# Fused gated block, feed-forward, three attention stages and two mixture-of-experts layers

A Trainium2 kernel in raw Bass, and a series of changes to it. Each change is traced through the code, then its result is given.

The kernel pushes 16 sequences of 128 tokens through named stages (ctx, sio, ffn, three attention stages, two expert layers), mostly as loops over two pairs of four-sequence blocks. The tensor engine fills PSUM banks `T`, `U`, `A` and `Bk`; the scalar and vector engines read them into SBUF, Pool splits `f` into bf16 parts and does statistics, and the sync queue moves scratch data. Many shared buffers are `Handoff` rings, each with a `filled` and a `freed` semaphore: a fill waits for `freed` to reach `at(stage, k)`, which is base + k + 1, and the ring's depth stands in `freed` as starting credit. `release` raises `filled` when an instruction completes, waits for that count on the same queue, and only then raises the `freed` semaphores of what it read. `ssq_done` counts completed sum-of-squares instructions, whose unused outputs go to `junk` slices laid over `cmp1` and `cmp2`.

## The inputs

The reference program's inputs, by name, type and shape:

~~~text
x: float32 [16, 128, 128]
ctx_1024: float32 [16, 128, 128]
mask_Bx1xS2_if1: int32 [16, 1, 128]
mask_Bx1xSxS2_if1: int32 [16, 1, 128, 128]
L0_attn_w_ln_z: float32 [128, 128]
L0_attn_b_ln_z: float32 [128]
L0_attn_w_dt: float32 [128, 128]
L0_attn_b_dt: float32 [128]
L0_attn_w_y: float32 [128, 128]
L0_attn_b_y: float32 [128]
L0_attn_w_yact: float32 [128, 128]
L0_attn_b_yact: float32 [128]
L0_attn_h0: float32 [128]
L0_attn_w_fc: float32 [512, 128]
L0_attn_b_fc: float32 [512]
L0_attn_w_fcact: float32 [512, 128]
L0_attn_b_fcact: float32 [512]
L0_attn_w_out: float32 [128, 512]
L0_attn_b_out: float32 [128]
L0_attn_g_sio: float32 [128]
L0_attn_g_ffn: float32 [128]
L0_xattn_Wq: float32 [128, 128]
L0_xattn_bq: float32 [128]
L0_xattn_Wk: float32 [128, 128]
L0_xattn_bk: float32 [128]
L0_xattn_Wv: float32 [128, 128]
L0_xattn_bv: float32 [128]
L0_xattn_Wo: float32 [128, 128]
L0_xattn_bo: float32 [128]
L0_ffn_shared_gate: float32 [256, 128]
L0_ffn_shared_up: float32 [256, 128]
L0_ffn_shared_down: float32 [128, 256]
L0_ffn_gate_w: float32 [8, 128, 256]
L0_ffn_up_w: float32 [8, 128, 256]
L0_ffn_down_w: float32 [8, 256, 128]
L0_ffn_router_w: float32 [8, 128]
L0_ffn_routing_bias: float32 [8]
L1_attn_Wq: float32 [128, 128]
L1_attn_bq: float32 [128]
L1_attn_Wk: float32 [128, 128]
L1_attn_bk: float32 [128]
L1_attn_Wv: float32 [128, 128]
L1_attn_bv: float32 [128]
L1_attn_Wo: float32 [128, 128]
L1_attn_bo: float32 [128]
L1_xattn_Wv: float32 [128, 128]
L1_xattn_Wk: float32 [128, 128]
L1_xattn_Wq: float32 [128, 128]
L1_xattn_Wo: float32 [128, 128]
L1_xattn_bo: float32 [128]
L1_ffn_waff: float32 [8, 128]
L1_ffn_W1: float32 [8, 128, 512]
L1_ffn_b1: float32 [8, 512]
L1_ffn_W2: float32 [8, 512, 128]
L1_ffn_b2: float32 [8, 128]
L1_ffn_affinity_threshold: float32 []
~~~

## The kernel

This version passes the check below. Parts that the changes do not touch are left out, as marked.

~~~python
import concourse.bass as bass
from concourse import mybir
from contextlib import ExitStack, contextmanager
B, S, D, H = 16, 128, 128, 16
DH = D // H
NBLK = 4
GB = B // NBLK
BT = GB * S
NPAIR = NBLK // 2
NSTEP = 8
SB = B // NSTEP
ST = SB * S
FF0, I0, E0, TOPK = 512, 256, 8, 2
FF1, E1 = 512, 8
CAP_S, MIN_CAP = 256, 4
NTOP = 24
NPART = 3
ROW_M = NPART * NPART * DH
ROW_MASK = ROW_M + 2
NEG = -1.0e30
SCALE = float(DH) ** -0.5
LN_EPS, RMS_EPS = 1e-5, 1e-6
VC = DH + 1
STAGES = ["ctx", "sio", "ffn", "qp0", "ac0", "po0", "moe0", "qp1", "ac1", "po1", "qp2", "ac2", "po2",
          "aff", "route", "moe1"]
COLS = ["b_z", "b_dt", "b_y", "b_ya", "h0", "g_sio", "g_ffn", "b_out", "bq0", "bq0s", "bk0", "bk0s", "bo0",
# ... lines 27 to 34 left out
    def at(self, stage, k):
        return self.base[stage] + k + 1
    def freed_at(self, stage, k):
        return self.base[stage] + k + 1 + self.depth
    def slot(self, stage, k):
        return (self.base[stage] + k) % self.depth
class Chain:
    def __init__(self, eng, sem, settled=None):
        self.eng, self.sem, self.base, self.k, self.settled = eng, sem, 0, 0, settled
    def settle(self):
        self.eng.sem_inc(self.settled, 1)
    def release(self, ins, filled, value, *freed):
        ins.then_inc(filled, 1)
        self.eng.wait_ge(filled, value)
        for r in freed:
            self.eng.sem_inc(r, 1)
# ... lines 51 to 57 left out
    def loop(self, count, per):
        start = self.base + self.k
        with self.eng.Fori(0, count) as i:
            self.base, self.k = i * per + start, 0
            yield i
            assert self.k == per, (self.k, per)
        self.base, self.k = start + count * per, 0
def program(nc, t):
    f32, bf16, i32 = mybir.dt.float32, mybir.dt.bfloat16, mybir.dt.int32
    ALU, ACT, AX = mybir.AluOpType, mybir.ActivationFunctionType, mybir.AxisListType
    with ExitStack() as ctx:
        def sb(name, shape, dt=f32):
            return ctx.enter_context(nc.sbuf_tensor(name, shape, dt))
        def sem(name):
            return ctx.enter_context(nc.semaphore(name))
        q_scr = nc.dram_tensor("q_scr", (3, NSTEP, NPART, D, ST), bf16, kind="Internal").ap()
        k_scr = nc.dram_tensor("k_scr", (3, NSTEP, NPART, D, ST), bf16, kind="Internal").ap()
        keymask_scr = nc.dram_tensor("keymask_scr", (B, S), bf16, kind="Internal").ap()
        disp_scr = nc.dram_tensor("disp_scr", (E1 * B, S), bf16, kind="Internal").ap()
# ... lines 77 to 91 left out
        head_cols = sb("head_cols", [128, 15 * H])
        rev = sb("rev", [128, E1])
        ones = sb("ones", [128, 128])
        halves = sb("halves", [128, 2, 4 * B])
        eps_tile = sb("eps_tile", [128, GB]); inv_d = sb("inv_d", [128, GB])
        keymask = sb("keymask", [B, S], bf16)
        bn = sb("bn", [128, GB, 6]); mv_b = sb("mv_b", [128, GB, 2]); mv = sb("mv", [128, B, 2]); rstd = sb("rstd", [128, B])
        rr = sb("rr", [128, B]); r2 = sb("r2", [128, B]); ssq = sb("ssq", [128, B])
        ps_a = sb("ps_a", [128, GB]); ps_b = sb("ps_b", [128, GB])
        xn_tm = sb("xn_tm", [128, 2, GB, D]); nT = sb("nT", [128, 2, BT])
        wa = sb("wa", [128, 2, 2 * BT]); wb = sb("wb", [128, 2, 2 * BT])
        f = sb("f", [128, 6, BT])
        parts = sb("parts", [128, 2, NPART, BT], bf16)
        oT = sb("oT", [128, 2, BT])
        stack = sb("stack", [128, 4, H * ST], bf16)
        qst = [stack[:, s, :].rearrange("p (h t) -> p h t", h=H) for s in (0, 1)]
        kst = [stack[:, s, :].rearrange("p (h t) -> p h t", h=H) for s in (2, 3)]
        v0x = sb("v0x", [128, B, H, VC]); v2x = sb("v2x", [128, B, H, VC])
        vx = [v0x, v0x, v2x]
        attnT = y_tok
        negm = sb("negm", [128, H, SB]); mp = sb("mp", [128, 2, H, SB], bf16); mT = sb("mT", [64, S], bf16)
        rec = sb("rec", [128, H]); o_tok = sb("o_tok", [128, 2, H, DH])
        qn = sb("qn", [128, S]); top8 = sb("top8", [128, 8]); selT = sb("selT", [128, B, H])
        sel = sb("sel", [128, S])
        rl = sb("rl", [128, GB, E0]); pr = sb("pr", [128, GB, E0]); rk = sb("rk", [128, GB, E0])
        cmp1 = sb("cmp1", [128, GB * E0, E0]); cmp2 = sb("cmp2", [128, GB * E0, E0])
        junk = [c.rearrange("p a b -> p (a b)")[:, k * D:(k + 1) * D] for c in (cmp1[:, :, :], cmp2[:, :, :]) for k in (0, 1)]
        wsum = sb("wsum", [128, GB]); wr = sb("wr", [128, 2, GB, E0])
        num = sb("num", [128, B, E1]); aff = sb("aff", [128, B, E1]); oh = sb("oh", [128, B, E1])
        a1 = sb("a1", [128, B, E1]); wn = sb("wn", [128, E1]); own = sb("own", [128, B]); mx = sb("mx", [128, B])
        xnorm = sb("xnorm", [128, B]); asum = sb("asum", [128, 1]); capv = sb("capv", [128, 1])
        negthr = sb("negthr", [128, 1]); rank = sb("rank", [128, B])
        affT = sel; ohT = sb("ohT", [128, S]); dT = sb("dT", [128, S], bf16)
        b2s = qn
        mask_i = wa[:, :, :].rearrange("p a n -> p (a n)").bitcast(i32).rearrange("p (b s) -> p b s", b=B)
        km_i = wb[0:B, 0, 0:S].bitcast(i32)
        aff_rows = wa[:, :, :].rearrange("p a n -> p (a n)").rearrange("p (b s) -> p b s", b=B)
        f_v = [f[:, k, :] for k in range(6)]
        ps = ctx.enter_context(nc.psum_tensor("ps", [128, 8, 512], f32))
        T, U = ps[:, 0, :], ps[:, 1, :]
        A = [ps[:, 2, :], ps[:, 3, :]]
        Bk = [ps[:, 4:6, :], ps[:, 6:8, :]]
        BF = [b.rearrange("p a n -> p (a n)") for b in Bk]
        hT = Handoff(sem, "bankT", 1, dict(ctx=4, sio=8, ffn=8, qp0=4, ac0=24, po0=4, moe0=4, qp1=8, ac1=24,
                                            po1=4, qp2=4, ac2=24, po2=4, aff=4, route=3))
        hU = Handoff(sem, "bankU", 1, dict(ctx=4, sio=4, ac0=16, moe0=4, qp1=2, ac1=16, ac2=16, aff=4, route=3))
        hA = Handoff(sem, "bankA", 2, dict(ctx=8, sio=4, ffn=4, ac0=64, moe0=36, qp1=4, ac1=64, ac2=64, moe1=4))
        hB = Handoff(sem, "bankB", 2, dict(ctx=4, sio=4, ffn=16, qp0=4, ac0=32, po0=4, moe0=72, qp1=4, ac1=32,
                                           po1=4, qp2=4, ac2=32, po2=4, route=2, moe1=64))
# ... lines 141 to 170 left out
        def blk(tile, b, n=GB):
            return tile[:, bass.ts(b, n), :]
        STAT = {s: 4 * k for k, s in enumerate(["sio", "qp0", "moe0", "qp1", "qp2", "aff"])}
        W_LOADS = 16 * (len(w) + 4)
        block = ctx.enter_context(nc.Block())
        @block.sync
        def _(sp):
# ... lines 178 to 224 left out
            def store_m(a, n, slot):
                sp.wait_ge(m_ready, n + (NSTEP * a + 1))
                for k in range(2):
                    sp.dma_start(stack[ROW_M + k:ROW_M + k + 1, slot, :], mT[k * H * SB:(k + 1) * H * SB, :])\
                      .then_inc(m_stored, 16)
# ... lines 230 to 239 left out
            TENSOR = 16 * NSTEP
# ... lines 241 to 247 left out
            sp.wait_ge(dT_ready, 1)
            sp.dma_start(disp_scr, dT[:, :]).then_inc(disp_stored, 16)
            sp.wait_ge(disp_stored, 16)
            for e in range(E1):
# ... lines 252 to 259 left out
        def _(g):
            chain = Chain(g, pool_chain, pool_settled)
            def link(ins):
                chain(ins, settle=True)
# ... lines 264 to 313 left out
            def split_stage(stage, tensors):
                per = len(tensors)
                with chain.loop(NPAIR, 2 * (3 * per + sum(tensors))) as i:
                    for p in range(2):
                        for q, rope in enumerate(tensors):
                            k = per * p + q
                            g.wait_ge(hFV.filled, hFV.at(stage, i * (2 * per) + k))
                            chain.settle()
                            v, r = f[:, 2 * hFV.slot(stage, k), :], f[:, 2 * hFV.slot(stage, k) + 1, :]
# ... lines 323 to 345 left out
            with chain.loop(NBLK, 4) as b:
# ... lines 347 to 349 left out
                link(g.tensor_tensor(blk(x_tok, b), blk(x_tok, b), blk(y_tok, b), ALU.add))
                g.wait_ge(ssq_done, b * GB + GB)
                chain.settle()
                link(g.tensor_tensor(ps_b[:, :], ssq[:, q4], inv_d[:, :], ALU.mult))
# ... lines 354 to 372 left out
            g.tensor_tensor(wn[:, :], wn[:, :], halves[:, 1, 0:E1], ALU.pow).then_inc(wn_ready, 1)
            g.wait_ge(ssq_done, 2 * B)
            g.tensor_tensor(xnorm[:, :], ssq[:, :], halves[:, 1, 0:B], ALU.pow).then_inc(xnorm_ready, 1)
        @block.scalar
        def _(act):
# ... lines 378 to 383 left out
            act.dma_start(km_i, t["maskk"].rearrange("b o k -> (b o) k")).then_inc(masks_loaded, 16)
            act.wait_ge(consts_ready, 2)
            act.wait_ge(w_loaded, W_LOADS)
            def transposed(stage, i, k, p, scale=None, xn_freed=True):
                act.wait_ge(hT.filled, hT.at(stage, k))
                if xn_freed:
                    act.sem_inc(hXN.freed, 1)
                act.wait_ge(hNT.freed, hNT.at(stage, i * 2 + p))
                ins = (act.activation(nT[:, p, :], T, ACT.Copy) if scale is None
                       else act.activation(nT[:, p, :], T, ACT.Identity, scale=scale))
                link.release(ins, hNT.filled, hNT.at(stage, i * 2 + p), hT.freed)
            with link.loop(NPAIR, 0) as i:
                for p in range(2):
                    transposed("ctx", i, i * 2 + p, p)
                for p in range(2):
# ... lines 399 to 404 left out
                    k = i * 4 + (2 * p + 1)
                    act.wait_ge(hFV.filled, hFV.at("ctx", i * 4 + 2 * p))
                    act.wait_ge(hFV.freed, hFV.at("ctx", k))
                    link.release(act.activation(f[:, 2 * hFV.slot("ctx", 1), :], U, ACT.Copy),
                                 hFV.filled, hFV.at("ctx", k), hU.freed)
            with link.loop(NPAIR, 0) as i:
# ... lines 411 to 418 left out
                    act.activation(wa[:, p, BT:], Bk[p][:, 1, :], ACT.Sigmoid, bias=col["b_dt"])
                    act.activation(wb[:, p, 0:BT], Bk[p][:, 1, :], ACT.Sigmoid, bias=negbdt[:, :], scale=-1.0)\
                       .then_inc(hB.freed, 1)
                    act.wait_ge(hA.filled, hA.at("sio", n))
                    act.sem_inc(hNT.freed, 1)
                    link.release(act.activation(wb[:, p, BT:], A[p], ACT.Silu, bias=col["b_ya"]),
                                 hWB.filled, hWB.at("sio", n), hWA.filled, hA.freed)
                for p in range(2):
                    act.wait_ge(x1_done, i * 2 + (p + 1))
                    for j in range(GB):
                        tok = bass.ds(i * 8 + (4 * p + j), 1)
                        act.activation(junk[j], y_tok[:, tok, :].rearrange("p o d -> p (o d)"), ACT.Square,
                                       accum_out=ssq[:, tok]).then_inc(ssq_done, 1)
                    act.wait_ge(ssq_done, i * 8 + (4 * p + 4))
            with link.loop(NPAIR, 0) as i:
                for p in range(2):
                    transposed("ffn", i, i * 4 + p, p, scale=col["g_ffn"])
                for p in range(2):
                    for c in range(4):
                        k = 4 * p + c
                        act.wait_ge(hB.filled, hB.at("ffn", i * 8 + k))
                        if c == 3:
                            act.sem_inc(hNT.freed, 1)
                        act.wait_ge(hWA.freed, hWA.at("ffn", i * 8 + k))
                        act.activation(wa[:, k % 2, 0:BT], Bk[k % 2][:, 1, :], ACT.Silu, bias=col["b_fa%d" % c])\
                           .then_inc(hWA.filled, 1)
                    act.wait_ge(hA.filled, hA.at("ffn", i * 2 + p))
                    act.sem_inc(hWB.freed, 1)
                    act.wait_ge(hOT.freed, hOT.at("ffn", i * 2 + p))
                    link.release(act.activation(oT[:, p, :], A[p], ACT.Identity, bias=col["b_out"]),
                                 hOT.filled, hOT.at("ffn", i * 2 + p), hA.freed)
            def query_stage(a):
                stage = "qp%d" % a
                with link.loop(NPAIR, 0) as i:
                    for p in range(2):
                        transposed(stage, i, i * (4 if a == 1 else 2) + p, p)
                    for p in range(2):
                        n = i * 2 + p
                        if a == 0:
                            continue
                        act.wait_ge(hB.filled, hB.at(stage, n))
                        if a == 1:
                            for q, bias in enumerate(("bq1", "bk1")):
                                k = i * 4 + (2 * p + q)
                                act.wait_ge(hFV.freed, hFV.at(stage, k))
                                act.activation(f[:, 2 * hFV.slot(stage, q), :], Bk[p][:, q, :], ACT.Identity,
                                               bias=col[bias]).then_inc(hFV.filled, 1)
                            act.wait_ge(hF45.freed, hF45.at(stage, n))
                            link.release(act.activation(f[:, 4 + p, :], Bk[p][:, 0, :], ACT.Abs, bias=col["bq1"]),
                                         hF45.filled, hF45.at(stage, n), hB.freed)
                        else:
                            act.sem_inc(hNT.freed, 1)
                            act.wait_ge(hFV.freed, hFV.at(stage, n))
                            link.release(act.activation(f[:, 2 * hFV.slot(stage, p), :], Bk[p][:, 0, :], ACT.Copy),
                                         hFV.filled, hFV.at(stage, n), hB.freed)
            def attention(a):
                stage = "ac%d" % a
                def exps(n, u):
                    act.wait_ge(hB.filled, hB.at(stage, n * 4 + u))
                    if u == 3:
                        act.sem_inc(stack_freed, 1)
                    act.wait_ge(hWA.freed, hWA.at(stage, n * 4 + u))
                    link.release(act.activation(wa[:, u % 2, :], BF[u % 2], ACT.Exp, scale=SCALE),
                                 hWA.filled, hWA.at(stage, n * 4 + u), hB.freed)
                def store_o(n, j):
                    k = n * 3 + (1 + 2 * j)
                    if last[0]:
                        k = 22 + j
                    act.wait_ge(hT.filled, hT.at(stage, k))
                    act.sem_inc(hO.freed, 1)
                    link.release(act.activation(attnT[:, bass.ds(n * 2 + j, 1), :].rearrange("p o t -> p (o t)"),
                                                T[:, 0:S], ACT.Copy),
                                 attnT_done, n * 2 + (B * a + j + 1), hT.freed)
                last = [False]
                def step(n, p, is_last=False):
                    last[0] = is_last
                    for op, u in STEP:
                        if op == "B":
                            exps(n, u)
                        elif op == "O":
                            store_o(n, u)
                with link.loop(NSTEP // 2 - 1, 0) as i:
                    for p in range(2):
                        step(i * 2 + p, p)
                step(NSTEP - 2, 0)
                step(NSTEP - 1, 1, True)
            def output_stage(a):
                stage = "po%d" % a
                with link.loop(NPAIR, 0) as i:
                    for p in range(2):
                        n = i * 2 + p
                        act.wait_ge(hB.filled, hB.at(stage, n))
                        act.wait_ge(hOT.freed, hOT.at(stage, n))
                        link.release(act.activation(oT[:, p, :], Bk[p][:, 0, :], ACT.Identity, bias=col["bo%d" % a]),
                                     hOT.filled, hOT.at(stage, n), hB.freed)
# ... lines 514 to 516 left out
            with link.loop(NPAIR, 0) as i:
# ... lines 518 to 522 left out
                for p in range(2):
                    for e in range(E0 + 1):
                        k = i * 18 + (9 * p + e)
                        s = (p + e) % 2
                        act.wait_ge(hB.filled, hB.at("moe0", k * 2))
                        act.wait_ge(hWA.freed, hWA.at("moe0", k))
                        link.release(act.activation(wa[:, s, :], BF[0], ACT.Silu),
                                     hWA.filled, hWA.at("moe0", k), hB.freed)
            query_stage(1)
            attention(1)
            output_stage(1)
            query_stage(2)
            attention(2)
            output_stage(2)
            act.activation(a1[:, 0, :], w["waff"][:, :], ACT.Square).then_inc(waff_sq, 1)
            with link.loop(NPAIR, 0) as i:
                for p in range(2):
                    act.wait_ge(hXN.filled, hXN.at("aff", i * 2 + p))
                    act.wait_ge(ssq_done, i * 8 + (B + 4 * p))
                    for j in range(GB):
                        tok = bass.ds(i * 8 + (4 * p + j), 1)
                        act.activation(junk[j], xn_tm[:, p, j, :], ACT.Square,
                                       accum_out=ssq[:, tok]).then_inc(ssq_done, 1)
                    act.wait_ge(ssq_done, i * 8 + (B + 4 * p + 4))
                    act.wait_ge(hT.filled, hT.at("aff", i * 2 + p))
                    act.sem_inc(hXN.freed, 1)
                    act.activation(attnT[:, bass.ts(i * 2 + p, GB), :].rearrange("p b t -> p (b t)"), T, ACT.Copy)
                    act.wait_ge(hNT.freed, hNT.at("aff", i * 2 + p))
                    link.release(act.activation(nT[:, p, :], T, ACT.Copy),
                                 hNT.filled, hNT.at("aff", i * 2 + p), hT.freed)
            act.wait_ge(route_pe, 2)
            act.activation(capv[:, :], U[:, 0:1], ACT.Sigmoid, bias=negthr[:, :], scale=1.0 / (B * S * E1))\
# ... lines 555 to 572 left out
        def _(v):
# ... lines 574 to 593 left out
            def ln_wait(stage, i, p):
                v.wait_ge(rstd_done, i * 2 + (STAT[stage] + p + 1))
# ... lines 596 to 598 left out
            v.wait_ge(w_loaded, W_LOADS)
            v.wait_ge(consts_ready, 2)
            v.wait_ge(masks_loaded, 32)
            v.tensor_scalar(keymask[:, :], km_i, 0.0, NEG, ALU.is_equal, ALU.mult).then_inc(keymask_ready, 1)
            link(v.tensor_scalar(fullmask[:, :, :], mask_i, 0.0, NEG, ALU.is_equal, ALU.mult))
            v.sem_inc(masks_ready, 1)
            def rope(stage, i, p, k, per, b0, b1):
                v.wait_ge(hB.filled, hB.at(stage, i * 2 + p))
                v.wait_ge(hFV.freed, hFV.at(stage, i * (2 * per) + k))
                s = hFV.slot(stage, k)
                for q, (bias, tab) in enumerate(((b0, "cos"), (b1, "sin"))):
                    last = v.scalar_tensor_tensor(
                        out=f[:, 2 * s + q, :].rearrange("p (b t) -> p b t", b=GB),
                        in0=Bk[p][:, q, :].rearrange("p (b t) -> p b t", b=GB), scalar=col[bias],
                        in1=w[tab][:, :].unsqueeze(1).broadcast_to([128, GB, S]), op0=ALU.add, op1=ALU.mult)
                link.release(last, hFV.filled, hFV.at(stage, i * (2 * per) + k), hB.freed)
            def values(stage, i, p, k, bias, ready):
                v.wait_ge(hA.filled, hA.at(stage, k))
                s = 0 if stage == "ctx" else p
                link.release(v.tensor_tensor(v0x[:, bass.ts(i * 2 + p, GB), :, 0:DH],
                                             A[s].rearrange("p (b h d) -> p b h d", b=GB, h=H),
                                             bias[:, :].rearrange("p (h d) -> p h d", h=H).unsqueeze(1)
                                             .broadcast_to([128, GB, H, DH]), ALU.add),
                             v0_ready, ready, hA.freed)
            with link.loop(NPAIR, 0) as i:
                for p in range(2):
                    rope("ctx", i, p, 2 * p, 2, "bk0", "bk0s")
                    values("ctx", i, p, i * 4 + 2 * p, bv0, i * 2 + (p + 1))
                    v.wait_ge(hFV.filled, i * 4 + (2 * p + 2))
            v.wait_ge(hFV.freed, hFV.at("sio", 1))
            with link.loop(NPAIR, 2) as i:
                for p in range(2):
                    ln_wait("sio", i, p)
                    for j in range(GB):
                        tok = bass.ds(i * 8 + (4 * p + j), 1)
                        v.tensor_scalar(y_tok[:, tok, :].rearrange("p o d -> p (o d)"),
                                        x_tok[:, tok, :].rearrange("p o d -> p (o d)"), mv[:, tok, 0], rstd[:, tok],
                                        ALU.subtract, ALU.mult)
                    normalise("sio", i, p, r=rr)
# ... lines 638 to 668 left out
            with link.loop(NPAIR, 4) as i:
# ... lines 670 to 672 left out
                for p in range(2):
                    for c in range(4):
                        k = 4 * p + c
                        v.wait_ge(hWA.filled, hWA.at("ffn", i * 8 + k))
                        v.wait_ge(hWB.freed, hWB.at("ffn", i * 8 + k))
                        link.release(v.scalar_tensor_tensor(out=wb[:, k % 2, 0:BT], in0=Bk[k % 2][:, 0, :],
                                                            scalar=col["b_fc%d" % c], in1=wa[:, k % 2, 0:BT],
# ... lines 680 to 683 left out
            def query_stage(a):
                stage = "qp%d" % a
                with link.loop(NPAIR, 0 if a != 1 else SELECT_LINKS) as i:
                    for p in range(2):
                        ln_wait(stage, i, p)
                        normalise(stage, i, p)
                    for p in range(2):
                        if a == 0:
                            rope(stage, i, p, p, 1, "bq0", "bq0s")
                            v.sem_inc(hNT.freed, 1)
                        if a == 1:
                            values(stage, i, p, i * 2 + p, bv1, i * 2 + (NBLK + p + 1))
                            v.sem_inc(hNT.freed, 1)
                    if a == 1:
                        v.wait_ge(hU.filled, hU.at(stage, i))
                        v.sem_inc(hF45.freed, 2)
                        link(v.tensor_copy(qn[:, :], U[:, 0:S]), settle=True)
                        v.sem_inc(hU.freed, 1)
                        for _ in range(NTOP // 8):
                            link(v.max(top8[:, :], qn[:, :]), settle=True)
                            link(v.match_replace(qn[:, :], top8[:, :], qn[:, :], -1.0), settle=True)
                        link(v.tensor_scalar(sel[:, :], qn[:, :], 0.0, None, ALU.is_lt))
                        v.sem_inc(sel_ready, 1)
                        v.wait_ge(hT.filled, hT.at(stage, i * 4 + 2))
                        link(v.tensor_copy(selT[:, bass.ts(i, 8), :].rearrange("p b h -> p (b h)"), T[:, 0:S]))
                        v.sem_inc(hT.freed, 1)
            def attention(a):
                stage = "ac%d" % a
                def maxima(n, u):
                    j, g4 = u // 4, u % 4
                    v.wait_ge(hA.filled, hA.at(stage, n * 8 + u))
                    v.tensor_reduce(negm[:, g4 * 4:g4 * 4 + 4, j], A[u % 2].rearrange("p (h k) -> p h k", h=4),
                                    AX.X, ALU.max, negate=True).then_inc(hA.freed, 1)
                def m_parts(n):
                    v.wait_ge(hA.freed, hA.freed_at(stage, n * 8 + 7))
                    link(v.tensor_copy(mp[:, 0], negm[:, :, :]))
                    v.tensor_tensor(mp[:, 1], negm[:, :, :], mp[:, 0], ALU.subtract).then_inc(mp_ready, 1)
                def m_store(n, k):
                    v.wait_ge(hT.filled, hT.at(stage, k))
                    link.release(v.tensor_copy(mT[:, :], T.bitcast(bf16)[0:64, 0:S]),
                                 m_ready, n + (NSTEP * a + 1), hT.freed)
# ... lines 725 to 757 left out
            def output_stage(a):
                stage = "po%d" % a
                with link.loop(NPAIR, 4) as i:
                    for p in range(2):
                        add_output(stage, i * 2 + p, i * 2 + p)
            SELECT_LINKS = 1 + 2 * (NTOP // 8) + 1 + 1
            query_stage(0)
            attention(0)
            output_stage(0)
            v.wait_ge(hFV.freed, hFV.at("moe0", 1))
            with link.loop(NPAIR, 2 * 10 + 2 + 4) as i:
                for p in range(2):
                    ln_wait("moe0", i, p)
                    normalise("moe0", i, p)
                for p in range(2):
                    n = i * 2 + p
                    v.wait_ge(hU.filled, hU.at("moe0", n))
                    link.release(v.tensor_tensor(rl[:, :, :], U[:, 0:GB * E0].rearrange("p (b e) -> p b e", b=GB),
                                                 rbias[:, :].unsqueeze(1).broadcast_to([128, GB, E0]), ALU.add),
# ... lines 777 to 779 left out
                    p_e = pr[:, :, :].unsqueeze(3).broadcast_to([128, GB, E0, E0])
                    c1 = cmp1[:, :, :].rearrange("p (b e) j -> p b e j", b=GB)
                    c2 = cmp2[:, :, :].rearrange("p (b e) j -> p b e j", b=GB)
                    link(v.tensor_tensor(c1, p_j, p_e, ALU.is_gt))
# ... lines 784 to 794 left out
                for p in range(2):
                    n = i * 2 + p
                    x_b = x_tok[:, bass.ts(n, GB), :].rearrange("p b d -> p (b d)")
                    for e in range(E0 + 2):
                        if e < E0 + 1:
                            k, s = i * 18 + (9 * p + e), (p + e) % 2
                            v.wait_ge(hWA.filled, hWA.at("moe0", k))
                            v.wait_ge(hB.filled, hB.at("moe0", k * 2 + 1))
                            if e == E0:
                                v.sem_inc(hNT.freed, 1)
                            v.wait_ge(hWB.freed, hWB.at("moe0", k))
                            link.release(v.tensor_tensor(wb[:, s, :], wa[:, s, :], BF[1], ALU.mult),
                                         hWB.filled, hWB.at("moe0", k), hB.freed, hWA.freed)
                        if e > 0:
                            k, s = i * 18 + (9 * p + e - 1), (p + e - 1) % 2
                            v.wait_ge(hA.filled, hA.at("moe0", k))
                            v.sem_inc(hWB.freed, 1)
                            if e == 1:
# ... lines 813 to 820 left out
                                             scaled_ready, n * E0 + (m + 1), hA.freed)
                    v.wait_ge(scaled_used, n * E0 + (E0 + 2))
                    statistics(n)
            query_stage(1)
            attention(1)
            output_stage(1)
            query_stage(2)
            attention(2)
            output_stage(2)
            v.wait_ge(hFV.freed, hFV.at("aff", 1))
            v.wait_ge(route_pe, 1)
            link(v.tensor_copy(wn[:, :], U[:, 0:E1]))
            v.sem_inc(wn_raw, 1)
            with link.loop(NPAIR, 0) as i:
                for p in range(2):
                    ln_wait("aff", i, p)
                    normalise("aff", i, p)
                for p in range(2):
                    n = i * 2 + p
                    v.wait_ge(hU.filled, hU.at("aff", n))
                    v.sem_inc(hNT.freed, 1)
                    link.release(v.tensor_copy(num[:, bass.ts(n, GB), :].rearrange("p b e -> p (b e)"), U[:, 0:GB * E1]),
# ... lines 843 to 850 left out
            link(v.tensor_tensor(aff[:, :, :], num[:, :, :], a1[:, :, :], ALU.mult))
            v.tensor_reduce(asum[:, :], aff[:, :, :].rearrange("p b e -> p (b e)"), AX.X, ALU.add).then_inc(asum_ready, 1)
            link(v.tensor_reduce(own[:, :], aff[:, :, :], AX.X, ALU.max))
            own_b = own[:, :].unsqueeze(2).broadcast_to(be)
# ... lines 855 to 871 left out
            for c in range(NBLK):
                if c % 2 == 0:
                    v.wait_ge(hB.filled, hB.at("route", c // 2))
                G = Bk[c // 2][:, c % 2, :].rearrange("p (b s) -> p b s", b=GB)
# ... lines 876 to 917 left out
        def _(pe):
            mm, tr = nc.tensor.matmul, nc.tensor.transpose
            pe.wait_ge(consts_ready, 2)
            pe.wait_ge(w_loaded, W_LOADS)
            def all_free(stage, *all_rings):
                for r in all_rings:
                    pe.wait_ge(r.freed, r.at(stage, r.depth - 1))
            def transposes(stage, k, src):
                pe.wait_ge(hT.freed, hT.at(stage, k))
                for j in range(GB):
                    last = tr(T[:, j * S:(j + 1) * S], src(j), ident[:, :])
                last.then_inc(hT.filled, 1)
            def normalised(stage, i, k, p):
                pe.wait_ge(hXN.filled, hXN.at(stage, i * 2 + p))
                transposes(stage, k, lambda j: xn_tm[:, p, j, :])
            def back(stage, i, k, p):
                pe.wait_ge(hOT.filled, hOT.at(stage, i * 2 + p))
                transposes(stage, k, lambda j: oT[:, p, j * S:(j + 1) * S])
            def tokens_out(bank, p, wt, n_out, last_sem):
                for j in range(GB):
                    last = mm(bank[:, j * n_out:(j + 1) * n_out], nT[:, p, j * S:(j + 1) * S], wt, start=True, stop=True)
                last.then_inc(last_sem, 1)
            with pe.Fori(0, NPAIR) as i:
                for p in range(2):
                    normalised("ctx", i, i * 2 + p, p)
                for p in range(2):
                    n = i * 2 + p
                    pe.wait_ge(hNT.filled, hNT.at("ctx", n))
                    pe.wait_ge(hB.freed, hB.at("ctx", n))
                    mm(Bk[p][:, 0, :], w["wk0"][:, :], nT[:, p, :], start=True, stop=True)
                    mm(Bk[p][:, 1, :], w["wk0s"][:, :], nT[:, p, :], start=True, stop=True).then_inc(hB.filled, 1)
                    pe.wait_ge(hA.freed, hA.at("ctx", n * 2 + 1))
                    tokens_out(A[0], p, w["wv0"][:, :], D, hA.filled)
                    tokens_out(A[1], p, w["wv2"][:, :], D, hA.filled)
                    pe.wait_ge(hU.freed, hU.at("ctx", n))
                    mm(U, w["wk2"][:, :], nT[:, p, :], start=True, stop=True).then_inc(hU.filled, 1)
            all_free("sio", hA, hB)
            with pe.Fori(0, NPAIR) as i:
                for p in range(2):
                    normalised("sio", i, i * 4 + p, p)
                for p in range(2):
                    n = i * 2 + p
                    pe.wait_ge(hNT.filled, hNT.at("sio", n))
                    pe.wait_ge(hB.freed, hB.at("sio", n))
                    mm(Bk[p][:, 0, :], w["wz"][:, :], nT[:, p, :], start=True, stop=True)
                    mm(Bk[p][:, 1, :], w["wdt"][:, :], nT[:, p, :], start=True, stop=True).then_inc(hB.filled, 1)
                    pe.wait_ge(hA.freed, hA.at("sio", n))
                    mm(A[p], w["wya"][:, :], nT[:, p, :], start=True, stop=True).then_inc(hA.filled, 1)
                for p in range(2):
                    n = i * 2 + p
                    pe.wait_ge(hF45.filled, hF45.at("sio", n))
                    pe.wait_ge(hU.freed, hU.at("sio", n))
                    mm(U, w["wy"][:, :], f[:, 4 + p, :], start=True, stop=True).then_inc(hU.filled, 1)
                for p in range(2):
                    back("sio", i, i * 4 + (2 + p), p)
            all_free("ffn", hA, hB)
            with pe.Fori(0, NPAIR) as i:
                for p in range(2):
                    normalised("ffn", i, i * 4 + p, p)
                for p in range(2):
                    pe.wait_ge(hNT.filled, hNT.at("ffn", i * 2 + p))
                    for c in range(5):
                        if c < 4:
                            k = 4 * p + c
                            pe.wait_ge(hB.freed, hB.at("ffn", i * 8 + k))
                            fs = slice(c * 128, (c + 1) * 128)
                            mm(Bk[k % 2][:, 0, :], w["wfc"][:, fs], nT[:, p, :], start=True, stop=True)
                            mm(Bk[k % 2][:, 1, :], w["wfa"][:, fs], nT[:, p, :], start=True, stop=True)\
                              .then_inc(hB.filled, 1)
                        if c > 0:
                            k = 4 * p + c - 1
                            pe.wait_ge(hWB.filled, hWB.at("ffn", i * 8 + k))
                            if c == 1:
                                pe.wait_ge(hA.freed, hA.at("ffn", i * 2 + p))
                            mm(A[p], w["wout"][:, c - 1, :], wb[:, k % 2, 0:BT], start=(c == 1), stop=(c == 4))\
                              .then_inc(hWB.freed if c < 4 else hA.filled, 1)
                for p in range(2):
                    back("ffn", i, i * 4 + (2 + p), p)
            def query_stage(a):
                stage = "qp%d" % a
                all_free(stage, hB)
                with pe.Fori(0, NPAIR) as i:
                    for p in range(2):
                        normalised(stage, i, i * (4 if a == 1 else 2) + p, p)
                    for p in range(2):
                        n = i * 2 + p
                        pe.wait_ge(hNT.filled, hNT.at(stage, n))
                        pe.wait_ge(hB.freed, hB.at(stage, n))
                        names = (("wq0", "wq0s"), ("wq1", "wk1"), ("wq2",))[a]
                        for q, name in enumerate(names):
                            last = mm(Bk[p][:, q, :], w[name][:, :], nT[:, p, :], start=True, stop=True)
                        last.then_inc(hB.filled, 1)
                        if a == 1:
                            pe.wait_ge(hA.freed, hA.at(stage, n))
                            tokens_out(A[p], p, w["wv1"][:, :], D, hA.filled)
                    if a == 1:
                        pe.wait_ge(hU.freed, hU.at(stage, i))
                        for b in range(8):
                            if b % 4 == 0:
                                pe.wait_ge(hF45.filled, hF45.at(stage, i * 2 + b // 4))
                            last = mm(U[:, 0:S], head_cols[:, (7 - b) * H:(15 - b) * H],
                                      f[:, 4 + b // 4, (b % 4) * S:(b % 4 + 1) * S], start=(b == 0), stop=(b == 7))
                        last.then_inc(hU.filled, 1)
                        pe.wait_ge(sel_ready, i + 1)
                        pe.wait_ge(hT.freed, hT.at(stage, i * 4 + 2))
                        tr(T[:, 0:S], sel[:, :], ident[:, :]).then_inc(hT.filled, 1)
                        pe.wait_ge(hT.freed, hT.at(stage, i * 4 + 3))
                        pe.sem_inc(hT.filled, 1)
                        pe.sem_inc(hT.freed, 1)
            def attention(a):
# ... lines 1028 to 1070 left out
                    for q in range(8):
                        h = hh * 8 + q
                        last = mm(U[:, h * VC:(h + 1) * VC], wa[:, u % 2, q * S:(q + 1) * S],
                                  vx[a][:, bass.ds(n * 2 + j, 1), h, :].rearrange("p o c -> p (o c)"),
                                  start=True, stop=True)
                    last.then_inc(hU.filled if hh else hWA.freed, 1)
                def m_rows(n, k):
                    pe.wait_ge(mp_ready, n + (NSTEP * a + 1))
                    pe.wait_ge(hT.freed, hT.at(stage, k))
                    pe.sem_inc(pe_settled, 1)
                    tr(T.bitcast(bf16)[0:64, 0:S], mp[:, :, :, :].rearrange("p l h j -> p (l h j)"), identb[:, :])\
                      .then_inc(hT.filled, 1)
                def out_rows(n, j, k):
                    pe.wait_ge(hO.filled, hO.at(stage, n * 2 + j))
                    pe.wait_ge(hT.freed, hT.at(stage, k))
                    tr(T[:, 0:S], o_tok[:, j].rearrange("p h d -> p (h d)"), ident[:, :]).then_inc(hT.filled, 1)
                def step(n, p, m, do_a=True):
                    for op, u in STEP:
                        if op == "A" and do_a:
# ... lines 1090 to 1110 left out
            def output_stage(a):
                stage = "po%d" % a
                all_free(stage, hB)
                with pe.Fori(0, NPAIR) as i:
                    for p in range(2):
                        n = i * 2 + p
                        pe.wait_ge(attnT_done, n * GB + (B * a + GB))
                        pe.wait_ge(hB.freed, hB.at(stage, n))
                        mm(Bk[p][:, 0, :], w["wo%d" % a][:, :],
                           attnT[:, bass.ts(n, GB), :].rearrange("p b t -> p (b t)"), start=True, stop=True)\
                          .then_inc(hB.filled, 1)
                    for p in range(2):
                        back(stage, i, i * 2 + p, p)
# ... lines 1124 to 1126 left out
            with pe.Fori(0, NPAIR) as i:
                for p in range(2):
                    normalised("moe0", i, i * 2 + p, p)
                for p in range(2):
                    n = i * 2 + p
                    pe.wait_ge(hNT.filled, hNT.at("moe0", n))
                    pe.wait_ge(hU.freed, hU.at("moe0", n))
                    tokens_out(U, p, w["router"][:, :], E0, hU.filled)
                for p in range(2):
                    for e in range(E0 + 2):
                        if e < E0 + 1:
                            k = i * 18 + (9 * p + e)
                            pe.wait_ge(hB.freed, hB.at("moe0", k * 2 + 1))
                            for q, name in enumerate(("gate", "up")):
                                for c in range(2):
# ... lines 1142 to 1144 left out
                        if e > 0:
                            k, s = i * 18 + (9 * p + e - 1), (p + e - 1) % 2
                            pe.wait_ge(hWB.filled, hWB.at("moe0", k))
                            pe.wait_ge(hA.freed, hA.at("moe0", k))
                            for j in range(GB):
                                for c in range(2):
# ... lines 1151 to 1160 left out
            pe.wait_ge(waff_sq, 1)
            pe.wait_ge(hU.freed, hU.at("aff", 0))
            mm(U[:, 0:E1], ones[:, :], a1[:, 0, :], start=True, stop=True).then_inc(route_pe, 1)
            pe.wait_ge(wn_raw, 1)
            with pe.Fori(0, NPAIR) as i:
                for p in range(2):
                    pe.wait_ge(ssq_done, i * 8 + (B + 4 * p + 4))
                    normalised("aff", i, i * 2 + p, p)
                for p in range(2):
                    n = i * 2 + p
                    pe.wait_ge(hNT.filled, hNT.at("aff", n))
                    pe.wait_ge(hU.freed, hU.at("aff", n))
                    tokens_out(U, p, w["waff"][:, :], E1, hU.filled)
            pe.wait_ge(asum_ready, 1)
# ... lines 1175 to 1223 left out
STEP = [("A", 0), ("A", 1), ("B", 0), ("A", 2), ("A", 3), ("B", 1), ("V", 0), ("A", 4), ("A", 5), ("B", 2), ("V", 1),
        ("N", 0), ("A", 6), ("A", 7), ("P", 0), ("B", 3), ("V", 2), ("O", 0), ("V", 3), ("N", 1), ("M", 0), ("E", 0),
        ("O", 1)]
def kernel(**inputs):
# ... lines 1228 to 1269 left out
    for name, v in a.items():
        v = np.ascontiguousarray(v)
        arrays["in_" + name] = v
        aps[name] = nc.dram_tensor("in_" + name, v.shape, mb.dt.from_np(v.dtype), kind="ExternalInput").ap()
    aps["out"] = nc.dram_tensor("out_x", (B, S, D), mb.dt.float32, kind="ExternalOutput").ap()
# ... lines 1275 to 1277 left out
~~~

## The check

Each version is built for the chip and then run in the instruction-level simulator with its race detector on. The run must end, and the outputs must be finite and agree with the reference within bounds. A version can fail by a data race (a PSUM bank conflict among them), a semaphore race, a deadlock, NaN or inf, wrong values, a read of memory that it has not written, or a refusal by the build. The simulator fills memory that was never written with NaN and refuses most reads of bytes that still belong to an earlier tile.

## Change 1, to the kernel above

~~~diff
--- before.py
+++ after.py
@@ -970,7 +970,6 @@
                     mm(U, w["wy"][:, :], f[:, 4 + p, :], start=True, stop=True).then_inc(hU.filled, 1)
                 for p in range(2):
                     back("sio", i, i * 4 + (2 + p), p)
-            all_free("ffn", hA, hB)
             with pe.Fori(0, NPAIR) as i:
                 for p in range(2):
                     normalised("ffn", i, i * 4 + p, p)
@@ -995,7 +994,6 @@
                     back("ffn", i, i * 4 + (2 + p), p)
             def query_stage(a):
                 stage = "qp%d" % a
-                all_free(stage, hB)
                 with pe.Fori(0, NPAIR) as i:
                     for p in range(2):
                         normalised(stage, i, i * (4 if a == 1 else 2) + p, p)
@@ -1077,7 +1075,7 @@
                 def m_rows(n, k):
                     pe.wait_ge(mp_ready, n + (NSTEP * a + 1))
                     pe.wait_ge(hT.freed, hT.at(stage, k))
-                    pe.sem_inc(pe_settled, 1)
+                    pe.wait_ge(consts_ready, 2)
                     tr(T.bitcast(bf16)[0:64, 0:S], mp[:, :, :, :].rearrange("p l h j -> p (l h j)"), identb[:, :])\
                       .then_inc(hT.filled, 1)
                 def out_rows(n, j, k):
~~~

The `all_free` calls before ffn and in `query_stage` are removed, and `m_rows` waits on `consts_ready` where it incremented `pe_settled`. Two things are to be checked: whether each stage's own `hA.freed` and `hB.freed` waits protect every bank it first writes, and whether the transpose in `m_rows` is still held by both `mp_ready` and `hT.freed` without the `pe_settled` increment.

Ffn's first `Bk` writes wait for `hB.freed` at 9 and 10. Two are credit and four are ctx releases, so 9 holds three of sio's releases, made in order by the scalar engine: `Bk[0]` of trip 2 is read, and 10 covers `Bk[1]`. `hA` waits for 13 and 14 after twelve fills, with `all_free("sio", hA, hB)` kept, and covers sio trips 2 and 3 alike. In the query stages every `hB` base is even, so `hB.at(stage, n)` covers the same bank's fill two earlier. Moe0 has two releasing engines: `Bk[0]` is read by the scalar engine, whose `transposed` raises `hNT.filled` for qp1 after its moe0 releases; `Bk[1]` waits for 138, which is 2 + 136, every release.

In `m_rows`, `mp_ready` rises when `m_parts` completes `mp[:, 1]`, and `hT.freed` needs the previous reader of `T`. Both waits still precede `tr`. The increment of `pe_settled` was the tensor queue's own and held nothing there; `consts_ready` had reached 2 at the block's start.

Verdict: it passes the check.

Result: the version passed the check.

## Change 2, to the kernel above

~~~diff
--- before.py
+++ after.py
@@ -622,9 +622,9 @@
                              v0_ready, ready, hA.freed)
             with link.loop(NPAIR, 0) as i:
                 for p in range(2):
+                    v.wait_ge(hFV.filled, i * 4 + 2 * p)
                     rope("ctx", i, p, 2 * p, 2, "bk0", "bk0s")
                     values("ctx", i, p, i * 4 + 2 * p, bv0, i * 2 + (p + 1))
-                    v.wait_ge(hFV.filled, i * 4 + (2 * p + 2))
             v.wait_ge(hFV.freed, hFV.at("sio", 1))
             with link.loop(NPAIR, 2) as i:
                 for p in range(2):
~~~

In the vector engine's ctx loop the `hFV.filled` wait moves from after `values` to before `rope`, with its target lowered by two. Two things are to be checked: whether increments of `hFV.filled` by the vector and scalar engines still come in a fixed order, and whether the scalar engine's last ctx fill of `f` is ordered before the vector engine next uses `f`.

In ctx the vector engine's `rope` makes fills 0, 2, 4 and 6 of `hFV`, and the scalar engine makes 1, 3, 5 and 7. Before its fill the scalar engine waits for `hFV.at("ctx", i * 4 + 2 * p)`, that is 1, 3, 5, 7, each made by the `rope` just before. The moved wait asks for `i * 4 + 2 * p`: 0, 2, 4, 6. The 0 passes at once; each later value is reached only by the scalar fill before it. The two engines therefore alternate strictly, and every count from 1 to 8 has one possible maker.

The eighth fill, the scalar engine's, is no longer awaited inside the loop. After the loop stands `v.wait_ge(hFV.freed, hFV.at("sio", 1))`. Eight ctx fills precede sio, so this asks for 10: two credits and eight releases. Pool's `split_stage` waits for `hFV.filled` at 8 before it takes that last fill. The vector engine passes into sio only when the scalar engine's last ctx fill is complete and has been consumed.

Verdict: it passes the check.

Result: the version passed the check.

## Change 3, on top of change 2

~~~diff
--- before.py
+++ after.py
@@ -425,11 +425,11 @@
                                  hWB.filled, hWB.at("sio", n), hWA.filled, hA.freed)
                 for p in range(2):
                     act.wait_ge(x1_done, i * 2 + (p + 1))
+                    act.wait_ge(ssq_done, i * 8 + 4 * p)
                     for j in range(GB):
                         tok = bass.ds(i * 8 + (4 * p + j), 1)
                         act.activation(junk[j], y_tok[:, tok, :].rearrange("p o d -> p (o d)"), ACT.Square,
                                        accum_out=ssq[:, tok]).then_inc(ssq_done, 1)
-                    act.wait_ge(ssq_done, i * 8 + (4 * p + 4))
             with link.loop(NPAIR, 0) as i:
                 for p in range(2):
                     transposed("ffn", i, i * 4 + p, p, scale=col["g_ffn"])
@@ -951,7 +951,6 @@
                     tokens_out(A[1], p, w["wv2"][:, :], D, hA.filled)
                     pe.wait_ge(hU.freed, hU.at("ctx", n))
                     mm(U, w["wk2"][:, :], nT[:, p, :], start=True, stop=True).then_inc(hU.filled, 1)
-            all_free("sio", hA, hB)
             with pe.Fori(0, NPAIR) as i:
                 for p in range(2):
                     normalised("sio", i, i * 4 + p, p)
@@ -970,7 +969,6 @@
                     mm(U, w["wy"][:, :], f[:, 4 + p, :], start=True, stop=True).then_inc(hU.filled, 1)
                 for p in range(2):
                     back("sio", i, i * 4 + (2 + p), p)
-            all_free("ffn", hA, hB)
             with pe.Fori(0, NPAIR) as i:
                 for p in range(2):
                     normalised("ffn", i, i * 4 + p, p)
@@ -995,7 +993,6 @@
                     back("ffn", i, i * 4 + (2 + p), p)
             def query_stage(a):
                 stage = "qp%d" % a
-                all_free(stage, hB)
                 with pe.Fori(0, NPAIR) as i:
                     for p in range(2):
                         normalised(stage, i, i * (4 if a == 1 else 2) + p, p)
~~~

The scalar engine's `ssq_done` wait moves before each group of squares, and the `all_free` calls before sio, ffn and the query stages are removed. Two things are to be checked: whether the last group's writes to `junk` are complete before `cmp1` and `cmp2` are reused, and whether each stage's first writes to `A` and `Bk` follow the previous stage's last reads of those banks.

Sixteen sio squares each raise `ssq_done` by one, in groups of four on separate slices `junk[0]` to `junk[3]`. The moved wait asks for 0, 4, 8 and 12, so each group follows the earlier one's writes. `cmp1` is next written in moe0, at `link(v.tensor_tensor(c1, p_j, p_e, ALU.is_gt))`. Before that the vector engine passes ffn's waits on `hWA.filled`, raised by Silu work queued behind the squares on an engine that the Trainium skill calls strict FIFO. The last group is complete by then.

Sio's `hB` waits, 5 and 6, cover `rope`'s releases of `Bk[0]` and `Bk[1]`. `hA` at 9 is one short of 2 + 8, but `normalised` first needs tiles the vector engine makes after its last `values` release of `A[0]`; 10 for `A[1]` needs all. Ffn's 9 and 10 on `hB`, 13 and 14 on `hA`, cover sio's scalar releases in order. Qp0's 25 and 26 follow ffn's releases, and qp2's 177 and 178 follow po1's, each made in order by one engine. For qp1, `hNT.filled` follows the scalar engine's moe0 reads of `Bk[0]`, and 138 is every release.

Verdict: it passes the check.

Result: the version passed the check.

## Change 4, to the kernel above

~~~diff
--- before.py
+++ after.py
@@ -425,11 +425,11 @@
                                  hWB.filled, hWB.at("sio", n), hWA.filled, hA.freed)
                 for p in range(2):
                     act.wait_ge(x1_done, i * 2 + (p + 1))
+                    act.wait_ge(ssq_done, i * 8 + 4 * p)
                     for j in range(GB):
                         tok = bass.ds(i * 8 + (4 * p + j), 1)
                         act.activation(junk[j], y_tok[:, tok, :].rearrange("p o d -> p (o d)"), ACT.Square,
                                        accum_out=ssq[:, tok]).then_inc(ssq_done, 1)
-                    act.wait_ge(ssq_done, i * 8 + (4 * p + 4))
             with link.loop(NPAIR, 0) as i:
                 for p in range(2):
                     transposed("ffn", i, i * 4 + p, p, scale=col["g_ffn"])
~~~

The scalar engine's wait on `ssq_done` in the sio stage moves from after each group of four squares to before it, with its target lowered by four. Two things are to be checked: whether each group's writes to `junk[j]` follow the previous group's writes there, and whether the final group's writes finish before `cmp1`, `cmp2` and `ssq` are next used.

The scalar engine runs sixteen squares in sio, four to a group, and each raises `ssq_done` by one on completion. Inside a group `junk[0]` to `junk[3]` are four separate slices of `cmp1` and `cmp2`. The moved wait asks for `i * 8 + 4 * p`: 0, 4, 8 and 12. Group b starts only when 4b squares are complete, which is every square of the earlier groups, so each write to `junk[j]` follows the previous one there.

For the final group, Pool reads `ssq` behind `g.wait_ge(ssq_done, b * GB + GB)`, which at `b = 3` asks for all 16. The next squares, in aff, stand behind a wait for at least `B`, also 16. `cmp1` and `cmp2` are next written by the vector engine in moe0. It has by then passed ffn's `v.wait_ge(hWA.filled, hWA.at("ffn", i * 8 + k))`, met by Silu activations queued behind the squares; the Trainium skill calls ScalarE's queue strict FIFO. The last squares are complete before any of these uses.

Verdict: it passes the check.

Result: the version passed the check.
